# A change to a kernel

A Trainium2 kernel in raw Bass. Each change is traced through the code before it is run; then its result is given, and at the end why.

## The inputs

From the reference program:

~~~python
kernel_name = 'mk_sandwich_d2_jaxref_r8_a6b464'
~~~

The reference program's inputs, by name, type and shape:

~~~text
L0_attn_x: float32 [8, 256, 256]
L0_attn_Wq: float32 [256, 256]
L0_attn_Wk: float32 [256, 256]
L0_attn_Wv: float32 [256, 256]
L0_attn_Wo: float32 [256, 256]
L0_ffn_Wr: float32 [64, 256]
L0_ffn_router_bias: float32 [64]
L0_ffn_affinity: float32 [64, 4]
L0_ffn_te_W1: float32 [128, 256]
L0_ffn_te_b1: float32 [128]
L0_ffn_te_W2: float32 [4, 128]
L0_ffn_te_b2: float32 [4]
L0_ffn_Wg: float32 [64, 256, 64]
L0_ffn_Wu: float32 [64, 256, 64]
L0_ffn_Wd: float32 [64, 64, 256]
L0_ffn_Sg: float32 [2, 256, 256]
L0_ffn_Su: float32 [2, 256, 256]
L0_ffn_Sd: float32 [2, 256, 256]
L1_attn_Wq: float32 [128, 256]
L1_attn_Wk: float32 [128, 256]
L1_attn_Wv: float32 [256, 256]
L1_attn_Wog: float32 [256, 256]
L1_attn_Wig: float32 [8, 256]
L1_attn_big: float32 [8]
L1_attn_Wfg: float32 [8, 256]
L1_attn_bfg: float32 [8]
L1_attn_gamma: float32 [8, 32]
L1_attn_Wout: float32 [256, 256]
L1_ffn_w_gate: float32 [256, 1024]
L1_ffn_w_up: float32 [256, 1024]
L1_ffn_w_down: float32 [1024, 256]
~~~

## The kernel

This version passes the check below. Parts that the changes do not touch are left out, as marked.

~~~python
from contextlib import ExitStack
import numpy as np
import concourse.bass as bass
from concourse import mybir
ALU = mybir.AluOpType
ACT = mybir.ActivationFunctionType
AXX = mybir.AxisListType.X
F32 = mybir.dt.float32
F32R = mybir.dt.float32r
BF16 = mybir.dt.bfloat16
F16 = mybir.dt.float16
U32 = mybir.dt.uint32
P = 128
NB, T, D = 8, 256, 256
# ... lines 15 to 19 left out
H0, HD0 = 16, 16
# ... lines 21 to 44 left out
def build(nc, io, out):
    ctx = ExitStack()
    with ctx:
# ... lines 48 to 51 left out
        SS = ctx.enter_context(nc.psum_tensor("S", [P, 2048], F32))
        S = [SS[:, i * 512:(i + 1) * 512] for i in range(4)]
# ... lines 54 to 70 left out
        best0 = sb("best0", [P, H0, 3])
        onesr = sb("onesr", [P, 2, 2 * HD0])
# ... lines 73 to 86 left out
            def view(shape, dt=F32):
                n = int(np.prod(shape[1:]))
                words = n if dt in (F32, U32) else (n + 1) // 2
                v = arena[0:shape[0], at[0]:at[0] + words]
                at[0] += words
                assert at[0] * 4 <= nbytes, (name, at[0] * 4)
                if dt != F32:
                    v = v.bitcast(dt)
                if len(shape) == 3:
                    v = v.rearrange("p (a b) -> p a b", b=shape[2])
                if len(shape) == 4:
                    v = v.rearrange("p (a b c) -> p a b c", b=shape[2], c=shape[3])
                return v
# ... lines 100 to 102 left out
        view, rewind = views("attn_w", 29 * 1024)
        wq0 = view([P, KC, H0 * HD0])
        wk0 = view([P, KC, H0 * HD0])
# ... lines 106 to 111 left out
        rewind()
        comb = view([P, NT, E])
        rank = view([P, NT, E])
        rmask = view([P, NT, E])
        maskb = view([P, E, NT], BF16)
        maskt = rmask.rearrange("p i e -> p (i e)")[:, 0:NT * E // 2].bitcast(BF16).rearrange("p (i e) -> p i e", e=E)
        top = view([P, NT, 8])
        rZ = view([P, NT])
        rS = view([P, NT])
        rewind()
        values16 = view([P, E, NT], F16)
        view([P, NT, E])
        marks, mark = (view([P, E, NT], F16) for _ in range(2))
        rewind()
        ab = view([P, 4, 512])
        c1 = view([P, 1, 512], BF16)
        c2 = view([P, 2, 512], BF16)
        c3 = view([P, 3, 512], BF16)
        tallies = [view([P, 512], BF16) for _ in range(2)]
        rewind()
        view([P, NT, D])
        wr = view([P, KC, E])
        wq1 = view([P, KC, 256])
        wk1 = view([P, KC, 256])
        wv1 = view([P, KC, D])
        wog1 = view([P, KC, D])
        wo1 = view([P, KC, D])
        gam = view([P, KC])
        wgates = view([P, KC, 32 + H1])
        big = view([H1, 1])
        bfg = view([H1, 1])
        big15 = view([H1, 1])
        bfg15 = view([H1, 1])
        raw = sb("raw", [P, RING, BW])
        parts = sb("parts", [P, NI * 2 * BW + 4096], F32R)
        wpart = parts[:, 0:NSH * 2 * BW].rearrange("p (a k w) -> p a k w", a=NSH, k=2)
        hp = parts[:, NSH * 2 * BW:NSH * 2 * BW + 4096].rearrange("p (m k t) -> p m k t", m=4, k=2)
        sel1 = parts[:, NI * 2 * BW + 2048:NI * 2 * BW + 3072].rearrange("p (h t) -> p h t", h=H1)
        gA = parts[:, NI * 2 * BW + 3072:NI * 2 * BW + 3072 + T]
        words = [0]
        def in_parts(n):
            words[0] += 2 * KC * n
            return parts[:, words[0] - 2 * KC * n:words[0]].rearrange("p (k c w) -> p k c w", k=2, c=KC)
        wq_p, wk_p, wv_p, wo_p, xn_p, z_p = (in_parts(n) for n in (512, 512, D, D, T, T))
        qk_at = parts[:, NI * 2 * BW - 4096:]
        qm0, kh0, kl0 = (parts[:, 8192 + i * 2048:10240 + i * 2048].rearrange("p (b g t) -> p b g t", b=2, g=4)
                         for i in range(3))
        qh0, nmh, nm0, selc = (parts[:, 14336 + i * T:14592 + i * T] for i in range(4))
        q1, k1 = (qk_at[:, 4096 + i * 1024:4096 + (i + 1) * 1024].rearrange("p (k g t) -> p k g t", k=2, g=2)
                  for i in range(2))
        lastw = parts[:, 0:NI * 2 * BW].rearrange("p (n k w) -> p n k w", n=NI, k=2)
        hsp = parts[:, NI * 2 * BW:].rearrange("p (k j t) -> p k j t", k=2, j=4)
        te1 = sb("te1", [P, KC, P])
        te_b1 = sb("te_b1", [P, 1])
        te2 = sb("te2", [P, ND])
        te_b2 = sb("te_b2", [NB, ND])
        aff = sb("aff", [ND, E])
        rbias = sb("rbias", [P, E])
        lg_all = sb("lg_all", [P, NT, E])
        xmT = sb("xmT", [P, KC, NB])
        view, rewind = views("work", 42 * 1024)
# ... lines 173 to 179 stand in the diff
        zf = view([P, T])
        xn2T = view([P, KC, T])
        rewind()
        sgl = [view([P, 512]) for _ in range(2)]
        hf = [view([P, 512]) for _ in range(2)]
        rsel = view([P, NT, E])
        tdx = view([ND, NB, P])
        dom = view([P, NB, E])
        topi = view([P, NT, 8], U32)
        rmx = view([P, NT])
        row = view([P, NT, TOPK])
        row_sum = view([P, NT, TOPK])
        row_hi = view([P, NT, TOPK], F16)
        row_lo = view([P, NT, TOPK], F16)
        at_lo, at_hi = ([view([P, 4, XB * TOPK], F16).rearrange("p i (x k) -> p i x k", k=TOPK) for _ in range(2)]
                        for _ in range(2))
        nblk = view([P, E])
        upto = view([P, E])
        slot0 = view([P, E])
        past = view([P, E])
        ebcol = view([P, 1])
        shst = [view([P, 512]) for _ in range(2)]
        lg = lg_all[:]
        rewind()
        more_weights = view([P, 4, 512]).rearrange("p a b -> p (a b)")
        more_weights = [more_weights[:, 0:BW], more_weights[:, BW:2 * BW],
                        lg_all[:].rearrange("p i e -> p (i e)")[:, 0:BW]]
        xg = view([P, RING, 2 * D]).rearrange("p n (b d) -> p n b d", b=2)
        xT = view([P, 2, 2 * D]).rearrange("p n (b c t) -> p n b c t", b=2, c=KC)
        yflat = view([P, RING, 2 * D])
        ysb = yflat.rearrange("p n (b h d) -> p n b h d", b=2, h=2)
        gat1 = yflat.rearrange("p (t n) (k d) -> p t (n k) d", t=2, d=D)
        sgx = view([P, 2, 2 * P])
        hx = view([P, 2, 2 * P])
        sum1, tmp0 = sgx, hx
        rewind()
        view([P, 4, 512])
        tmp2 = view([P, 2, D])
        hb = view([P, 8, 512])
        rewind()
        view([P, 2, D])
        view([P, KC, T])
        view([P, 2, D])
        v1 = view([P, 2, H1, DV1 + 1])
        eo = view([P, 2, D])
        gi = view([H1, T])
        gf = view([H1, T])
        gls = view([H1, T])
        gF = view([H1, T])
        gm = view([H1, T])
        gAf = view([H1, T])
        gG = view([H1, T])
        ones1 = view([H1, T])
        gcol = view([P, 2, H1])
        em = view([P, 2, H1])
        dec = [view([P, 384]) for _ in range(2)]
        wt = [view([P, 384]) for _ in range(4)]
        den = view([P, 2, H1])
        hn = view([P, 2, D])
        hc = view([P, 2, D])
        sq = hn
# ... lines 241 to 258 left out
        names = """x_in x_more w_qk w_a w_te w_raw0 w_raw1 w_raw2 w_raw3 w_ffn w_c pool_c const_done
            ln_mv ln_rs
            a_xn a_xt a_xtc a_qk a_q a_k a_vps a_v a_sc a_mx a_nmx a_nmt a_nmh a_nm a_st a_exp a_cut a_pv a_zn a_ztc a_y
            a_wh a_wl a_xtl a_ztl a_yr a_xn2 a_x2t a_x2c a_xall a_xlo a_xm a_lg a_lgc
# ... lines 263 to 278 left out
        ln_at = {what: 3 * NB + i for i, what in enumerate(ln_order)}
# ... lines 280 to 290 left out
        def head_pairs(w):
            return w.rearrange("p c (n r e) -> p (c n) r e", r=2, e=HD0)
        def head_rows(w):
            return w.rearrange("p c (n e) -> p (c n) e", e=HD0)
        def twice(w):
            return head_rows(w).unsqueeze(2).to_broadcast([P, KC * H0, 2, HD0])
# ... lines 297 to 303 left out
        def _(sp):
# ... lines 305 to 354 left out
            for half in range(2):
                sp.wait_ge(s["e_dn"], XPAIR)
                if half:
                    sp.wait_ge(s["f_wl"], NSH + RING)
                sp.dma_start(raw[:], io["ffn"][half * RING:(half + 1) * RING].rearrange("n p w -> p n w")
# ... lines 360 to 371 left out
        def _(pool):
# ... lines 373 to 377 left out
            def causal(b, u):
                p = pt[(8 * b + u) % 6]
                pool.wait_ge(s["a_exp"], 8 * b + u + 1)
                for half in range(2):
                    diagonal = p[:, :, 2 * half * P:(2 * half + 1) * P]
# ... lines 383 to 399 left out
            for v in vpad:
# ... lines 401 to 407 left out
            pool.memset(onesr[:], 0.0)
# ... lines 409 to 413 left out
            for k in range(2):
                pool.memset(onesr[:, k, k * HD0:(k + 1) * HD0], 1.0)
# ... lines 416 to 517 left out
                    denominators(0, cp)
                    head_event(0, cp)
                    gathers(3)
                    continue
                ln_event(ln_at["out", b - 1], cp)
                if more:
                    gather_rows(b + 3, (2, 3))
                ln_event(ln_at["res", b - 1], cp)
                if more:
                    gather_rows(b + 3, (4,))
                if b + 2 < NB:
                    ln_event(ln_at["moe", b + 2], cp)
                denominators(b, cp)
                head_event(b, cp)
                if more:
                    gather_rows(b + 3, (5, 6, 7))
                    shared_row(b + 3)
            base += 4 * NB
            for i in range(STEPS + 4):
                u, n = divmod(i, NI)
                if i == 5:
                    ln_event(ln_at["out", NB - 1], cp)
                if i == 6:
                    ln_event(ln_at["res", NB - 1], cp)
                if i < STEPS and u and n in (5, 6):
                    ln_event(base + 2 * (u - 1) + n - 5, cp)
            ln_event(base + 2 * (NUNIT - 1), cp, 4)
        @block.scalar
        def _(act):
            def input_copy(b):
                act.wait_ge(s["a_xt"], b + 1)
                act.activation(xn_p[:, 0], halves(O), ACT.Copy).then_inc(s["a_xtc"], 1)
            def query_copies(b, g):
                act.wait_ge(s["a_qk"], 4 * b + g + 1)
                act.activation(qh0, O[:, 0:T], ACT.Copy)
                act.activation(kh0[:, b % 2, g, :], O[:, T:2 * T], ACT.Copy).then_inc(s["a_q"], 1)
            def maxima_copy(b):
                act.wait_ge(s["a_nmt"], b + 1)
                act.activation(nmh, Z[:, 0:T], ACT.Copy).then_inc(s["a_nmh"], 1)
            def exponentials(b, u):
                n = 8 * b + u
                act.wait_ge(s["a_st"], n + 1)
                if n >= 6:
                    act.wait_ge(s["a_pv"], (n - 6) // 4 + 1)
                at = 512 * turned_banks(b, u)
                act.activation(pt[n % 6], SS[:, at:at + 1024].rearrange("p (r x) -> p r x", r=2)[:, :, 0:384], ACT.Exp
                               ).then_inc(s["a_exp"], 1)
            def output_copy(b, c):
                act.wait_ge(s["a_zn"], 2 * b + c + 1)
                act.activation(z_p[:, 0, c, :], zf, ACT.Copy).then_inc(s["a_ztc"], 1)
            def next_input_copies(b):
                act.wait_ge(s["a_x2t"], b + 1)
                if b:
                    act.wait_ge(s["a_xm"], b)
                act.activation(xn2T, halves(O), ACT.Copy).then_inc(s["a_x2c"], 1)
                act.activation(xr[:, 0, :, b * T:(b + 1) * T], halves(O), ACT.Copy).then_inc(s["a_xall"], 1)
            def attention(i):
                now, nxt, prev = 0 <= i < NB, 0 <= i + 1 < NB, 0 <= i - 1 < NB
                if now:
                    maxima_copy(i)
                if nxt:
                    query_copies(i + 1, 1)
# ... lines 580 to 590 stand in the diff
                    if 0 <= i + 2 < NB and u == 6:
                        query_copies(i + 2, 0)
                    if now and u == 7:
                        output_copy(i, 0)
            act.wait_ge(s["w_qk"], 32)
            for w, wp, scale in ((wq0, wq_p, 0.25), (wk0, wk_p, 1.0)):
                act.activation(head_pairs(wp[:, 0]), twice(w), ACT.Copy, scale=scale).then_inc(s["a_wh"], 1)
            def high_weights(j):
                act.wait_ge(s[f"w_raw{j}"], 16)
                act.activation(wpart[:, j, 0, :], raw[:, j, :], ACT.Copy).then_inc(s["f_wh"], 1)
            for i in range(-2, NB + 2):
                attention(i)
                if i == -2:
                    act.wait_ge(s["w_a"], 48)
                    for w, wp in ((wv0, wv_p), (wo0, wo_p)):
                        act.activation(wp[:, 0], w, ACT.Copy).then_inc(s["a_wh"], 1)
                if i == NB - 1:
                    act.wait_ge(s["a_vps"], NB)
                    for j in range(NSH - 1):
                        high_weights(j)
            act.wait_ge(s["t_mm"], 1)
            act.wait_ge(s["w_te"], 96)
            act.activation(h1T[:], S[3][:, 0:NB], ACT.Gelu, bias=te_b1[:, 0:1], scale=1.0 / T).then_inc(s["t_act"], 1)
            high_weights(NSH - 1)
            def hidden_unit(n):
                act.wait_ge(s["f_g"], n + 1)
                if n >= 2:
                    act.wait_ge(s["f_h"], n - 1)
                act.activation(sgl[n % 2], S[n % 2][:], ACT.Silu).then_inc(s["f_sg"], 1)
                if n == 0:
                    act.wait_ge(s["t_vec"], 1)
                    act.activation(td[:], tl[:], ACT.Exp).then_inc(s["t_act"], 1)
                act.wait_ge(s["f_h"], n + 1)
                act.activation(hp[:, n % 4, 0, :], hf[n % 2], ACT.Copy).then_inc(s["f_hh"], 1)
            def shared_rows(q):
                act.wait_ge(s["f_blk"], q + 1)
                for k in (2 * q, 2 * q + 1):
                    if k >= 2:
                        act.wait_ge(s[f"sh_o{k % 2}"], 16 * (k // 2))
                    act.activation(shst[k % 2], (T0, T1, Z, O)[k % 4], ACT.Copy).then_inc(s["f_rows"], 1)
            def masks_by_tile():
                act.wait_ge(s["r_mask"], 1)
                act.activation(maskt, maskb.rearrange("p e i -> p i e"), ACT.Copy).then_inc(s["r_mask"], 1)
            def token_marks(c):
                act.wait_ge(s["r_hot"], 2 * c + 1)
                for i in range(4):
                    last = act.activation(at_hi[c % 2][:, i].rearrange("p x k -> p (x k)"),
                                          at_hi[c % 2][:, i].rearrange("p x k -> p (x k)"), ACT.Copy,
                                          scale=rowid[:, 4 * c + i, 0:1])
                last.then_inc(s["r_oh"], 1)
            for n in range(AHEAD):
                hidden_unit(n)
                if n == 5:
                    masks_by_tile()
                if n in (6, 10):
                    shared_rows((n - 6) // 4)
                if n == 10:
                    token_marks(0)
            for c in range(1, 4):
                token_marks(c)
            shared_rows(2)
            def expert_inputs(i):
# ... lines 653 to 761 left out
                if i % 4 == 0 and i:
                    act.wait_ge(s["d_cmp"], i // 4)
                act.activation(ab[:, i % 4, :], hb[:, i % 8, :], ACT.Abs).then_inc(s["d_abs"], 1)
            def high_hidden(i):
                act.wait_ge(s["d_hs"], i + 1)
                if i >= 4:
                    act.wait_ge(s["d_dn"], i - 3)
                act.activation(hsp[:, 0, i % 4, :], hb[:, i % 8, :], ACT.Copy).then_inc(s["d_hh"], 1)
            silu(0)
            for i in range(STEPS + 3):
                if i < STEPS:
                    magnitudes(i)
                if i >= 3 and i % 4 != 3:
                    high_hidden(i - 3)
                if i == 2:
                    head_rows_copy(NB)
                if i + 1 < STEPS:
                    silu(i + 1)
                if i == 9:
                    final_input_copy(NB - 1)
                if i >= 3 and i % 4 == 3:
                    high_hidden(i - 3)
            act.wait_ge(s["ln_rs"], LAST_LN)
            for t in range(2):
                last = act.activation(hb[:, 0, t * D:(t + 1) * D], LAST_ROWS[1][:, t * D:(t + 1) * D], ACT.Copy,
                                      scale=rstd[:, 2 + t:3 + t])
            last.then_inc(s["d_y"], 1)
        @block.tensor
        def _(pe):
            def transposes(src, bank):
                for t in range(2):
                    for c in range(KC):
                        last = pe.transpose(bank[:, c * T + t * P:c * T + (t + 1) * P], src[:, t, c * P:(c + 1) * P],
                                            ident[:])
                return last
            def project(dst, lhs, rhs, t):
                for c in range(KC):
                    last = pe.matmul(dst, lhs[:, c, t * P:(t + 1) * P], rhs[:, c, :], start=(c == 0), stop=(c == KC - 1))
                return last
            for n in ("a_xall", "c_xall"):
                pe.sem_inc(s[n], 1)
            def input_transposes(b):
                pe.wait_ge(s["a_xn"], b + 1)
                if b:
                    pe.wait_ge(s["a_q"], 4 * b)
                    pe.wait_ge(s["a_k"], 4 * b)
                transposes(xn, O).then_inc(s["a_xt"], 1)
            def three(dst, a, b, start, stop):
                pe.matmul(dst, a(0), b(0), start=start, stop=False, skip_group_check=True)
                pe.matmul(dst, a(0), b(1), start=False, stop=False, skip_group_check=True)
                return pe.matmul(dst, a(1), b(0), start=False, stop=stop, skip_group_check=True)
            def project_parts(dst, lhs, rhs, t):
                for c in range(KC):
                    last = three(dst, lambda k: lhs[:, k, c, t * P:(t + 1) * P], lambda k: rhs[:, k, c, :],
                                 c == 0, c == KC - 1)
                return last
            M = (SS[:, 0:1024], TT)
            def project_qk(b, g):
                if g == 0:
                    pe.wait_ge(s["a_xtl"], b + 1)
                else:
                    pe.wait_ge(s["a_q"], 4 * b + g)
# ... lines 824 to 829 stand in the diff
                    for c in range(KC):
                        last = three(O[:, o:o + T], lambda k: w[:, k, c, g * P:(g + 1) * P],
                                     lambda k: xn_p[:, k, c, :], c == 0, c == KC - 1)
                last.then_inc(s["a_qk"], 1)
            def project_v(b):
                pe.wait_ge(s["a_q"], 4 * b + 2)
# ... lines 836 to 843 stand in the diff
            def cover(dst, mask, n):
                pe.matmul(dst, identb[:], bc(mask[:].unsqueeze(1), [P, n, P]), start=True, stop=False,
                          skip_group_check=True)
            def diagonals(bank, mask):
                cover(bank[:, 0:512].rearrange("p (h t) -> p h t", t=T)[:, :, 0:P], mask, 2)
            def scores(nb, b, u):
                if nb is not None:
                    pe.wait_ge(s["a_k"], 4 * nb + (u ^ 1) // 2 + 1)
                    if 8 * nb + u >= 2:
                        pe.wait_ge(s["a_mx"], 8 * nb + u - 1)
                if nb is not None:
                    for r in range(2):
                        diagonals(M[u % 2][:, r * 512:(r + 1) * 512], mask_ts)
                def plain(r, late):
                    g, j = (u ^ 1) // 2, 2 * ((u ^ 1) % 2) + r
                    rows = slice(32 * j, 32 * j + 32)
                    bank = M[u % 2][:, r * 512:(r + 1) * 512]
                    dst, to, fro = (bank[:, P:3 * P], slice(P, T), slice(0, T))
                    if not late:
                        dst, to, fro = bank[:, 0:P], slice(0, P), slice(0, P)
                    return pe.matmul(dst, qm0[rows, nb % 2, g, to], kh0[rows, nb % 2, g, fro], start=False, stop=True,
                                     skip_group_check=True)
                def turned(r, half, k):
                    g, j = u // 2, 2 * (u % 2) + r
                    rows = slice(32 * j, 32 * j + 32)
                    side = (kh0, kl0)[k][rows, b % 2, g, half * P:(half + 1) * P] if k < 2 else                         bc(selc[rows, 2 * u + r:2 * u + r + 1], [32, P])
                    top = (qm0[rows, b % 2, g, :] if k < 2 else nm0[rows, :])[:, half * P:T]
                    bank = S[turned_banks(b, u) + r]
                    return pe.matmul(bank[:, 2 * half * P:(2 + half) * P], side, top,
                                     start=k == 0 and half == 0, stop=k == 2,
                                     skip_group_check=True)
                for late in (True, False):
                    if nb is not None:
                        for r in range(2):
                            last = plain(r, late)
                if nb is not None:
                    last.then_inc(s["a_sc"], 1)
                if b is not None:
                    if u == 0:
                        pe.wait_ge(s["a_nm"], b + 1)
                    pe.wait_ge(s["a_exp"], 8 * b + u - (b == NB - 1 and u > 0))
                    if b == NB - 1 and u == 1:
                        pe.wait_ge(s["a_mx"], 8 * NB)
                    for k in range(3):
                        for half in range(2):
                            for r in range(2):
                                last = turned(r, half, k)
                    last.then_inc(s["a_st"], 1)
            def maxima_rows(b):
                pe.wait_ge(s["a_nmx"], b + 1)
                if b:
                    pe.wait_ge(s["a_zn"], 2 * b - 1)
                for t in range(2):
                    last = pe.transpose(Z[:, t * P:(t + 1) * P], nmx[:, t, :], ident[:])
                last.then_inc(s["a_nmt"], 1)
            def values(b, c):
                pe.wait_ge(s["a_cut"], 8 * b + 4 * c + 4)
                pe.wait_ge(s["a_v"], b + 1)
                if c and b + 1 < NB:
                    pe.wait_ge(s["a_nm"], b + 2)
                elif c:
                    pe.wait_ge(s["a_zn"], 2 * b + 1)
                elif b:
                    pe.wait_ge(s["a_yr"], b)
                for r in range(2):
                    for half in range(2):
# ... lines 910 to 916 stand in the diff
                last.then_inc(s["a_pv"], 1)
            def project_out(b):
                pe.wait_ge(s["a_ztl"], 2 * b + 2)
                if b == 0:
                    pe.wait_ge(s["a_wl"], 4)
                for t in range(2):
                    last = project_parts(Z[:, t * D:(t + 1) * D], z_p, wo_p, t)
# ... lines 924 to 929 stand in the diff
                    pe.wait_ge(s["a_k"], last_group)
                else:
                    pe.wait_ge(s["a_lgc"], b)
                transposes(xn_all[:, 2 * b:2 * b + 2, :], O).then_inc(s["a_x2t"], 1)
            def router_logits(b):
                pe.wait_ge(s["a_xall"], b + 2)
                if b == 0:
                    pe.wait_ge(s["w_a"], 48)
                if b + 3 < NB:
                    pe.wait_ge(s["a_q"], 4 * (b + 3) + 3)
                    pe.wait_ge(s["a_k"], 4 * (b + 3) + 3)
                for t in range(2):
                    last = project(O[:, t * E:(t + 1) * E], xn2T, wr, t)
                last.then_inc(s["a_lg"], 1)
            def attention(i):
                now, nxt, prev = 0 <= i < NB, 0 <= i + 1 < NB, 0 <= i - 1 < NB
                if now:
                    maxima_rows(i)
# ... lines 948 to 961 stand in the diff
                        router_logits(i - 2)
                    if 0 <= i + 2 < NB and u == 5:
                        input_transposes(i + 2)
                    if now and u == 5:
                        values(i, 0)
                    if 0 <= i + 2 < NB and u == 6:
                        project_qk(i + 2, 0)
                if 0 <= i + 2 < NB:
                    project_qk(i + 2, 1)
            input_transposes(0)
            pe.wait_ge(s["a_wl"], 2)
            project_qk(0, 0)
            project_qk(0, 1)
            pe.wait_ge(s["const_done"], 1)
            for i in range(-1, NB + 2):
                attention(i)
            pe.wait_ge(s["a_exp"], 8 * NB)
            pe.wait_ge(s["a_mx"], 8 * NB)
            pe.wait_ge(s["a_lgc"], NB)
            pe.wait_ge(s["a_xm"], NB)
            pe.wait_ge(s["w_te"], 96)
            for c in range(KC):
                last = pe.matmul(S[3][:, 0:NB], te1[:, c, :], xmT[:, c, :], start=(c == 0), stop=(c == KC - 1))
            last.then_inc(s["t_mm"], 1)
            def task_logits():
                pe.wait_ge(s["t_act"], 1)
                pe.matmul(S[3][0:NB, 0:ND], h1T[:], te2[:], start=True, stop=True).then_inc(s["t_mm"], 1)
            def task_rows():
                pe.wait_ge(s["t_vec"], 2)
                pe.transpose(S[3][0:ND, 0:NB], td[:], ident[0:NB, 0:NB]).then_inc(s["t_mm"], 1)
            def domains():
                pe.wait_ge(s["t_vec"], 3)
                for i in range(NB):
                    last = pe.matmul(S[3][:, i * E:(i + 1) * E], tdx[:, i, :], aff[:], start=True, stop=True)
                last.then_inc(s["t_mm"], 1)
            def expert_counts():
                pe.wait_ge(s["r_mask"], 2)
                for i in range(NT):
                    last = pe.matmul(S[3][:, 0:E], onesb[:], maskt[:, i, :], start=(i == 0), stop=(i == NT - 1))
                last.then_inc(s["r_tot"], 1)
            def ranks(k):
                pe.wait_ge(s["r_used"], k + 1)
                ranks_of = S[3][:].rearrange("p (i e) -> p i e", e=E)
                for j in range(8 * k + 8):
                    n = min(8, 8 * k + 7 - j)
                    if j >= 8 * k:
                        last = pe.matmul(ranks_of[:, j - 8 * k, :], cumb[:], maskt[:, j, :], start=(j == 0), stop=(n == 0),
                                         skip_group_check=True)
                    if n:
                        pe.matmul(ranks_of[:, 8 - n:8, :], onesb[:], bc(maskt[:, j:j + 1, :], [P, n, E]),
                                  start=(k == 1 and j == 0), stop=False, skip_group_check=True)
                last.then_inc(s["r_tot"], 1)
            def block_table():
                pe.wait_ge(s["r_ebc"], 1)
                pe.wait_ge(s["r_used"], 3)
                pe.transpose(S[3][0:1, 0:XB], ebcol, ident[:]).then_inc(s["r_ebT"], 1)
            def block_rows(c):
                pe.wait_ge(s["r_oh"], c + 1)
                pe.wait_ge(s["r_hot"], 2 * c + 2)
                if c == 0:
                    pe.wait_ge(s["r_eb"], 1)
# ... lines 1023 to 1027 left out
            pe.wait_ge(s["a_xall"], NB + 1)
# ... lines 1029 to 1110 left out
            def expert_down(i):
# ... lines 1112 to 1114 left out
                for b in range(2):
                    for half in range(2):
                        r0, o = 64 * half, b * EW + 2 * P
                        last = pe.matmul(Y[i % 2][:, half * 512 + b * P:half * 512 + (b + 1) * P],
# ... lines 1119 to 1264 left out
                if i == 0:
                    pe.wait_ge(s["c_hv"], NB)
                if i == NI:
                    pe.wait_ge(s["c_xall"], NB + 1)
                if n == 0 and u >= 2:
                    pe.wait_ge(s["d_x"], u - 1)
                rows_down((u + 1) % 2, lambda k: hsp[:, k, n % 4, :], lambda k: lastw[:, n, k, 2 * KC * P:BW],
                          n == 0, n == NI - 1).then_inc(s["d_dn"], 1)
            for i in range(STEPS + 5):
                if 2 <= i < STEPS:
                    hidden(i)
                if i == 2:
                    head_rows(NB)
                if i == 4:
                    output_rows(NB)
                if i == 9:
                    final_input_transposes(NB - 1)
                if i >= 5:
                    down2(i - 5)
        @block.vector
        def _(dve):
            def ln_stats(srcs, event, ch):
                ln_moments(srcs, ch)
                dve.wait_ge(s["ln_rs"], event + 1)
            def ln_moments(srcs, ch):
                for t, src in enumerate(srcs):
                    last = dve.bn_stats(st[:, t, :], src)
                ch(last)
                for t in range(2):
                    last = dve.bn_aggr(mv[:, t, :], st[:, t, :])
                last.then_inc(s["ln_mv"], 1)
            def ln_apply(dsts, srcs):
                for t, (dst, src) in enumerate(zip(dsts, srcs)):
                    last = dve.tensor_scalar(dst, src, mv[:, t, 0:1], rstd[:, t:t + 1], ALU.subtract, ALU.mult)
                return last
            def tile(i):
                return x_sb[:, bass.ds(i, 1), :].squeeze(1)
            ch = Chain(dve, s["cha"])
            ln_count = [0]
            def moments(srcs):
                ln_count[0] += 1
                ln_moments(srcs, ch)
            def moments_ready():
                dve.wait_ge(s["ln_rs"], ln_count[0])
            def input_stats(b):
                if b == 1:
                    dve.wait_ge(s["x_more"], 16)
                moments([tile(2 * b + t) for t in range(2)])
            def input_norm(b):
                moments_ready()
                if b:
                    dve.wait_ge(s["a_xt"], b)
                ln_apply([xn[:, t, :] for t in range(2)], [tile(2 * b + t) for t in range(2)]).then_inc(s["a_xn"], 1)
            def input_low(b):
                dve.wait_ge(s["a_xtc"], b + 1)
                dve.tensor_tensor(xn_p[:, 1], halves(O), xn_p[:, 0], ALU.subtract).then_inc(s["a_xtl"], 1)
            def key_copies(b, g):
                dve.wait_ge(s["a_q"], 4 * b + g + 1)
                dve.scalar_tensor_tensor(qm0[:, b % 2, g, :], qh0, negm[:, 0:1], O[:, 0:T], ALU.mult, ALU.add)
                dve.tensor_tensor(kl0[:, b % 2, g, :], O[:, T:2 * T], kh0[:, b % 2, g, :], ALU.subtract
                                  ).then_inc(s["a_k"], 1)
            def value_copy(b):
# ... lines 1327 to 1333 stand in the diff
                h = 2 * (u ^ 1)
                pair = (SS[:, 0:1024], TT[:])[u % 2].rearrange("p (r x) -> p r x", r=2)
                dve.wait_ge(s["a_sc"], 8 * b + u + 1)
                dve.tensor_reduce(best0[:, h:h + 2, :], pair[:, :, 0:3 * P].rearrange("p r (k x) -> p r k x", x=P), AXX,
                                  ALU.max, negate=True).then_inc(s["a_mx"], 1)
            def spread_maxima(b):
                dve.wait_ge(s["a_mx"], 8 * b + 8)
                ch(dve.tensor_tensor(best0[:, :, 1], best0[:, :, 1], best0[:, :, 2], ALU.min))
                dve.tensor_copy(nmx.rearrange("p t (n h) -> p t n h", h=H0),
                                bc(best0[:, :, 0:2].rearrange("p h t -> p t h").unsqueeze(2), [P, 2, P // H0, H0])
                                ).then_inc(s["a_nmx"], 1)
            def maxima_low(b):
                dve.wait_ge(s["a_nmh"], b + 1)
                dve.scalar_tensor_tensor(nm0, nmh, negm[:, 0:1], Z[:, 0:T], ALU.mult, ALU.add).then_inc(s["a_nm"], 1)
            def normalise(b, c):
                dve.wait_ge(s["a_pv"], 2 * b + c + 1)
                ch(dve.reciprocal(rinv, Z[:, T:2 * T]))
                dve.tensor_tensor(zf, rinv, Z[:, 0:T], ALU.mult).then_inc(s["a_zn"], 1)
            def output_low(b, c):
                dve.wait_ge(s["a_ztc"], 2 * b + c + 1)
                dve.tensor_tensor(z_p[:, 1, c, :], zf, z_p[:, 0, c, :], ALU.subtract).then_inc(s["a_ztl"], 1)
            def output_stats(b):
                dve.wait_ge(s["a_y"], b + 1)
                moments([Z[:, t * D:(t + 1) * D] for t in range(2)])
            def output_norm(b):
                moments_ready()
                ch(ln_apply([tmp[:, t, :] for t in range(2)], [Z[:, t * D:(t + 1) * D] for t in range(2)]))
                dve.sem_inc(s["a_yr"], 1)
            def residual(b):
                both = x_sb[:, 2 * b:2 * b + 2, :]
                ch(dve.tensor_tensor(both, both, tmp, ALU.add))
                moments([tile(2 * b + t) for t in range(2)])
            def next_input_norm(b):
                moments_ready()
                ln_apply([xn_all[:, 2 * b + t, :] for t in range(2)], [tile(2 * b + t) for t in range(2)]
                         ).then_inc(s["a_xn2"], 1)
            def next_input_low(b):
                dve.wait_ge(s["a_x2c"], b + 1)
                dve.tensor_reduce(xmT[:, :, b:b + 1], xn2T, AXX, ALU.add).then_inc(s["a_xm"], 1)
                dve.wait_ge(s["a_xall"], b + 2)
                dve.tensor_tensor(xr[:, 1, :, b * T:(b + 1) * T], xn2T, xr[:, 0, :, b * T:(b + 1) * T],
                                  ALU.subtract).then_inc(s["a_xlo"], 1)
            def router_copy(b):
                dve.wait_ge(s["a_lg"], b + 1)
                dve.tensor_copy(lg_all[:, 2 * b:2 * b + 2, :],
                                O[:, 0:2 * E].rearrange("p (t e) -> p t e", e=E)).then_inc(s["a_lgc"], 1)
            def attention(i):
                now, nxt, prev = 0 <= i < NB, 0 <= i + 1 < NB, 0 <= i - 1 < NB
                if now:
                    maxima_low(i)
                if nxt:
                    key_copies(i + 1, 1)
                for u in range(8):
                    if nxt:
# ... lines 1388 to 1401 stand in the diff
                        router_copy(i - 2)
                    if prev and u == 4:
                        output_norm(i - 1)
                    if nxt and u == 4:
                        key_copies(i + 1, 3)
                    if prev and u == 4:
                        residual(i - 1)
                    if prev and u == 5:
                        next_input_norm(i - 1)
                    if 0 <= i + 2 < NB and u == 5:
                        input_low(i + 2)
                    if now and u == 5:
                        normalise(i, 0)
                    if 0 <= i - 2 < NB and u == 2:
                        next_input_low(i - 2)
                    if 0 <= i + 2 < NB and u == 6:
                        key_copies(i + 2, 0)
                    if 0 <= i + 3 < NB and u == 6:
                        input_stats(i + 3)
                if nxt:
                    spread_maxima(i + 1)
                if now:
                    output_low(i, 0)
            dve.wait_ge(s["pool_c"], 2)
            ch(dve.tensor_reduce(negm[:], ident[:].rearrange("p (j r h) -> p j r h", r=2, h=HD0)[:, :, 1, :],
                                 mybir.AxisListType.XY, ALU.add))
            ch(dve.tensor_scalar(negm[:], negm[:], -1.0, None, ALU.mult))
            ch(dve.tensor_reduce(rinv[:, 0:H0], ident[:].rearrange("p (n h) -> p h n", h=H0), AXX, ALU.add))
            ch(dve.tensor_copy(selc[:, 0:H0], rinv[:, 0:H0]))
            dve.wait_ge(s["x_in"], 16)
            input_stats(0)
            input_norm(0)
            dve.wait_ge(s["w_qk"], 32)
            for i, (w, wp, scale) in enumerate(((wq0, wq_p, 0.25), (wk0, wk_p, 1.0))):
                dve.wait_ge(s["a_wh"], i + 1)
                for r in range(2):
                    last = dve.scalar_tensor_tensor(head_pairs(wp[:, 1])[:, :, r, :], head_rows(w), scale,
                                                    head_pairs(wp[:, 0])[:, :, r, :], ALU.mult, ALU.subtract)
                last.then_inc(s["a_wl"], 1)
            for i in range(-2, NB + 2):
                attention(i)
                if i == -2:
                    dve.wait_ge(s["w_a"], 48)
                    for k, (w, wp) in enumerate(((wv0, wv_p), (wo0, wo_p))):
                        dve.wait_ge(s["a_wh"], k + 3)
                        dve.tensor_tensor(wp[:, 1], w, wp[:, 0], ALU.subtract).then_inc(s["a_wl"], 1)
                    dve.wait_ge(s["const_done"], 1)
            assert ln_count[0] == 3 * NB
            chr_ = ch
            def task_softmax():
                dve.wait_ge(s["w_te"], 96)
                dve.wait_ge(s["t_mm"], 2)
                chr_(dve.tensor_tensor(tl[:], S[3][0:NB, 0:ND], te_b2[:], ALU.add))
                chr_(dve.tensor_reduce(tm[:], tl[:], AXX, ALU.max, negate=True))
                dve.tensor_scalar(tl[:], tl[:], tm[:, 0:1], None, ALU.add).then_inc(s["t_vec"], 1)
            def task_weights():
                dve.wait_ge(s["t_act"], 2)
                chr_(dve.tensor_reduce(tm[:], td[:], AXX, ALU.add))
                chr_(dve.reciprocal(tm[:], tm[:]))
                dve.tensor_scalar(td[:], td[:], tm[:, 0:1], None, ALU.mult).then_inc(s["t_vec"], 1)
            def task_copies():
                dve.wait_ge(s["t_mm"], 3)
# ... lines 1464 to 1642 left out
            for i in range(XPAIR + 1):
                if i < XPAIR:
# ... lines 1645 to 1647 left out
                    for half in range(2):
                        last = dve.tensor_tensor(hx[64 * half:64 * half + 64, i % 2, :], sgx[64:128, i % 2, :],
# ... lines 1650 to 1952 left out
~~~

## The check

Each version is built for the chip and then run in the instruction-level simulator with its race detector on. The run must end, and the outputs must be finite and agree with the reference within bounds. A version can fail by a data race, a semaphore race, a deadlock, NaN or inf, wrong values, a read of memory that it has not written, or a refusal by the build. The simulator fills memory that was never written with NaN and refuses most reads of bytes that still belong to an earlier tile.

## Change 1, to the kernel above

~~~diff
--- before.py
+++ after.py
@@ -173,7 +173,7 @@
         xn = view([P, 2, D])
         xnT = view([P, KC, T])
         tmp = view([P, 2, D])
-        vpad = [view([P, 2, H0, 2 * HD0]) for _ in range(2)]
+        vpad = [view([P, 2, H0, 2 * HD0]) for _ in range(3)]
         pt = [view([P, 2, 384]) for _ in range(6)]
         nmx = view([P, 2, P])
         rinv = view([P, T])
@@ -580,11 +580,11 @@
                 for u in range(8):
                     if now:
                         exponentials(i, u)
-                    if 0 <= i - 2 < NB and u == 0:
+                    if 0 <= i - 2 < NB and u == 1:
                         next_input_copies(i - 2)
                     if nxt and u in (2, 4):
                         query_copies(i + 1, u // 2 + 1)
-                    if prev and u == 1:
+                    if prev and u == 2:
                         output_copy(i - 1, 1)
                     if 0 <= i + 2 < NB and u == 5:
                         input_copy(i + 2)
@@ -824,6 +824,8 @@
                     pe.wait_ge(s["a_k"], 4 * b + g)
                 if g == 2:
                     pe.wait_ge(s["a_v"], b + 1)
+                    if b >= 3:
+                        pe.wait_ge(s["a_xall"], b - 1)
                 if g == 3 and b >= 3:
                     pe.wait_ge(s["a_lgc"], b - 2)
                 for w, o in ((wq_p, 0), (wk_p, T)):
@@ -836,8 +838,6 @@
                 pe.wait_ge(s["a_k"], 4 * b + 2)
                 if b == 0:
                     pe.wait_ge(s["a_wl"], 3)
-                if b >= 3:
-                    pe.wait_ge(s["a_xall"], b - 1)
                 for t in range(2):
                     last = project_parts(O[:, t * D:(t + 1) * D], xn_p, wv_p, t)
                 last.then_inc(s["a_vps"], 1)
@@ -910,7 +910,7 @@
                         for what in range(2):
                             for u in range(4):
                                 p = pt[(8 * b + 4 * c + u) % 6][:, r, (2 * half) * P:(2 + half) * P]
-                                side = onesr[:, r, :] if what else vpad[b % 2][:, half, 8 * c + 2 * u + r, :]
+                                side = onesr[:, r, :] if what else vpad[b % 3][:, half, 8 * c + 2 * u + r, :]
                                 last = pe.matmul(Z[32 * u:32 * u + 32, what * T + half * P:(what + 1) * T], side, p,
                                                  start=(r == 0 and half == 0 and what == 0), stop=True,
                                                  skip_group_check=True)
@@ -924,6 +924,8 @@
                 last.then_inc(s["a_y"], 1)
             def next_input_transposes(b):
                 pe.wait_ge(s["a_xn2"], b + 1)
+                if b + 3 < NB:
+                    pe.wait_ge(s["a_v"], b + 4)
                 if b + 2 < NB:
                     last_group = 4 * (b + 3) + 2 if b + 3 < NB else 4 * NB
                     pe.wait_ge(s["a_q"], last_group)
@@ -948,14 +950,14 @@
                 for u in range(8):
                     if nxt or now:
                         scores(i + 1 if nxt else None, i if now else None, u)
-                    if 0 <= i - 2 < NB and u == 0:
+                    if nxt and u == 0:
+                        project_v(i + 1)
+                    if 0 <= i - 2 < NB and u == 1:
                         next_input_transposes(i - 2)
-                    if prev and u == 0:
+                    if prev and u == 1:
                         values(i - 1, 1)
                     if nxt and u in (2, 4):
                         project_qk(i + 1, u // 2 + 1)
-                    if nxt and u == 1:
-                        project_v(i + 1)
                     if prev and u == 3:
                         project_out(i - 1)
                     if 0 <= i - 2 < NB and u == 3:
@@ -1327,7 +1329,7 @@
                 dve.wait_ge(s["a_vps"], b + 1)
                 for k in range(2):
                     last = dve.tensor_copy(
-                        vpad[b % 2][:, :, k::2, k * HD0:(k + 1) * HD0].rearrange("p t h e -> p (t h) e"),
+                        vpad[b % 3][:, :, k::2, k * HD0:(k + 1) * HD0].rearrange("p t h e -> p (t h) e"),
                         O[:].rearrange("p (t h r e) -> p (t h) r e", t=2, r=2, e=HD0)[:, :, k, :])
                 last.then_inc(s["a_v"], 1)
             def maxima(b, u):
@@ -1388,14 +1390,14 @@
                         maxima(i + 1, u)
                     if 1 <= i + 2 < NB and u == 0:
                         input_norm(i + 2)
-                    if prev and u == 0:
+                    if nxt and u == 0:
+                        value_copy(i + 1)
+                    if prev and u == 1:
                         normalise(i - 1, 1)
                     if nxt and u == 2:
                         key_copies(i + 1, 2)
-                    if prev and u == 1:
+                    if prev and u == 2:
                         output_low(i - 1, 1)
-                    if nxt and u == 1:
-                        value_copy(i + 1)
                     if prev and u == 3:
                         output_stats(i - 1)
                     if 0 <= i - 2 < NB and u == 3:
~~~

### Trace

**Step 1. The hunks.**
- `vpad` grows from 2 to 3 views in the "work" arena, so `pt`, `nmx`, `rinv`, `zf` and `xn2T` shift.
- ACT: `next_input_copies(i - 2)` moves from u 0 to 1 (reads `O`, writes `xn2T`, `xr`). `output_copy(i - 1, 1)` moves from 1 to 2 (`zf`, `z_p`).
- `project_qk`, g == 2: gains `a_xall >= b - 1` for b >= 3. `project_v` loses it.
- `values`: index `vpad[b % 3]`.
- `next_input_transposes`: gains `a_v >= b + 4` if b + 3 < NB.
- PE: `project_v(i + 1)` moves to u 0; `next_input_transposes(i - 2)` and `values(i - 1, 1)` move to u 1.
- `value_copy`: index `vpad[b % 3]`.
- DVE: `value_copy(i + 1)` moves to u 0, `normalise(i - 1, 1)` to u 1, `output_low(i - 1, 1)` to u 2.

**Step 2. Space.** In words: `xn`, `xnT`, `tmp` 3 × 512 = 1536; `vpad` 3 × 1024 = 3072; `pt` 6 × 768 = 4608; `nmx`, `rinv`, `zf` 768; `xn2T` 512. The total is 10496 words = 41984 bytes, and the limit is 42 × 1024 = 43008. The assert holds with 1024 bytes left.

**Step 3. Is the third `vpad` zeroed before use?** `value_copy` fills only one 16-column half of each head's 32, and `values` reads all 32. The Pool code says `for v in vpad:`, which visits all three. Its body is left out, so how it signals is unseen. DVE waits `const_done` after attention(-2), and the first `value_copy` is at i = -1. A list loop needs no new name, and the printed waits ask only for a value of 1.

**Step 4. `vpad` reuse.** In attention(i), DVE writes slot (i+1)%3 at u 0. At i = 2 that is slot 0, last read by `values(0, 1)`, which PE issued in attention(1) at u 1. DVE ran `normalise(0, 1)` in attention(1) and waited `a_pv >= 2` there. Meanwhile batch 1 (slot 1) still awaits its second half and batch 2 holds slot 2, so the slots are disjoint. With two slots, batches 3 and 1 would have collided; modulo 3 parts them. At i = 6, batch 7 takes slot 1, last held by batch 4; `normalise(4, 1)` ran in attention(5).

**Step 5. Bank `O`, middle trip i = 3.** Up to u 5 the PE order is `project_v(4)`, `next_input_transposes(1)`, `project_qk(4, 2)`, `router_logits(1)`, `project_qk(4, 3)`, `input_transposes(5)`.
- `project_v(4)`: waits `a_q >= 18`, `a_k >= 18`, so both readers of `project_qk(4, 1)` are done. Was the lost `a_xall` wait needed? The x2 transposes of batch 1 now come after it, and those of batch 0 were covered by `a_xall` before `project_qk(3, 2)`.
- `next_input_transposes(1)`: waits `a_v >= 5`, which is `value_copy(4)` complete, the only reader of the v projection.
- `project_qk(4, 2)`: waits `a_xall >= 3`. PE's initial `sem_inc` gives 1, batches 0 and 1 give 3. The second ACT read of `O` carries that increment, and the first precedes it in the queue.
- `router_logits(1)`: waits `a_q >= 19`, `a_k >= 19`; `project_qk(4, 3)` waits `a_lgc >= 2`.
Each change of writer in the bank is closed by a completion count.

**Step 6. `O` at the ends.** At i = -1, 0, 1 there is no x2 transpose, and b = 0, 1, 2 skips the new wait. At i = 2, b = 3: `a_xall >= 2` is batch 0. At i = 6: x2 batch 4 waits `a_v >= 8`, reached by `value_copy(7)` at u 0. At i = 7, batch 5 has no `a_v` wait, but `project_qk(7, 2)` had waited `a_v >= 8`, and `last_group` is 32 for both counters. Batches 6 and 7 wait `a_lgc`. No `project_v` is left there.

**Step 7. Bank `Z` and `zf`.** `values(i-1, 1)` waits `a_nm >= i + 1`, so `maxima_rows(i)` has been read out. For b = 7 it waits `a_zn >= 15`. `project_out` at u 3 waits `a_ztl >= 2b + 2`; the move of `output_low` to DVE u 2 delays this but still issues it before `output_stats` at u 3. Could `normalise(i-1, 1)` overwrite `zf` while ACT reads half 0? `output_low(i-1, 0)` at the end of attention(i-1) waits `a_ztc` for that copy. `normalise(i, 0)` at u 5 follows `output_low(i-1, 1)`, which waited on ACT's copy. The reciprocal still passes through `ch` before its result is read.

**Step 8. `pt` depth and deadlock.** `exponentials(i, 2)` has n = 8i + 2 and waits `a_pv >= 2i`, which is `values(i-1, 1)`, now issued at PE u 1. Does PE need that exponential first? Scores at u 1 wait `a_exp >= 8i + 1`, only exponential 0. The x2 transposes wait `a_v`, whose copy waits `a_vps` from PE u 0 and stands behind maxima 0 and `input_norm(i + 2)`. So exponentials 0 and 1 fill the two free slots of six, and the third waits on work already released.

**Step 9. Remaining queue orders.** ACT u 1 waits `a_x2t`, issued after scores 1; PE u 2 needs exponential 1, queued earlier on ACT. `project_qk(i+1, 2)` waits `a_xall` from ACT u 1, before ACT's own `a_qk` wait at u 2. DVE u 1 needs `a_pv = 2i` from PE u 1; PE's scores 2 need only maxima 0. DVE u 2 waits `a_q`, then `a_ztc`, in the order in which ACT queues them. `next_input_low` needs `a_x2c`, `a_xall` from ACT u 1. No cycle appears. One new dependence is that scores 2 now stand behind `input_norm(i+2)`, so behind the `ln_rs` event for `input_stats` of the previous u 6. Where that event stands among the `causal` calls is left out.

**Step 10. Shifted aliases.** `xn2T` now covers words 9984 to 10495, under later views. Before later work, PE waits `a_exp`, `a_mx`, `a_lgc` and `a_xm` and then increments `t_mm`. `router_copy(7)` follows both DVE reads of `xn2T` and the PE read by `router_logits(7)`. ACT waits `t_mm` before its post-attention views, and DVE itself waited `a_pv = 16`. The `a_vps >= NB` wait before `high_weights` still follows the query copies of batch 7, so `wq_p` to `wv_p` are free.

**Step 11. Operands.** Shapes and engines are unchanged. The Trainium skill's PSUM page asks for semaphore guards by bank and quadrant; step 5 shows them for `O`.

**Step 12. Weighing.** The riskiest new access is the x2 transposes' write to `O` right after the value projection, closed by `pe.wait_ge(s["a_v"], b + 4)`; next is `vpad` reuse, closed by `normalise`'s `a_pv` wait. The waits that moved match the operations that moved. The remaining doubt is the unseen Pool order and the unseen memset signalling. The forecast is that the version passes.

Verdict before the run: it passes the check (chance of passing: 88 in 100).

### Result

The version passed the check.

## Why change 1 passed

A near version failed with a data race:

~~~text
RaceCondition: Single-core race (core 0)
WRITE(work) without proper synchronization with prior op READ(work) which is PE instruction #433, but this WRITE is only synchronized with PE instructions through #414.
Prior Instruction I-5342 :  PE Matmult wait:S[a_nm]>=2 out=[dt.float32@ZO_set:[[1024, 32], [1, 256]]] in=[dt.float32@work_set+6656:[[10752, 128], [1, 256]], dt.float32@work_set+1792:[[10752, 128], [1, 32]]] start_tensor_calc=True stop_tensor_calc=True tile_size=(128, 32) tile_position=(0, 0) 
Current Instruction I-10918 : DVE TensorCopy wait:S[a_vps]>=3 out=[dt.float32@work_set+1536:[[10752, 128], [64, 16], [1, 16]]] in=[dt.float32@ZO_set+512:[[1024, 128], [32, 16], [1, 16]]] 
~~~

From that version to this one:

~~~diff
--- before.py
+++ after.py
@@ -174,5 +174,5 @@
         xnT = view([P, KC, T])
         tmp = view([P, 2, D])
-        vpad = [view([P, 2, H0, 2 * HD0]) for _ in range(2)]
+        vpad = [view([P, 2, H0, 2 * HD0]) for _ in range(3)]
         pt = [view([P, 2, 384]) for _ in range(6)]
         nmx = view([P, 2, P])
@@ -911,5 +911,5 @@
                             for u in range(4):
                                 p = pt[(8 * b + 4 * c + u) % 6][:, r, (2 * half) * P:(2 + half) * P]
-                                side = onesr[:, r, :] if what else vpad[b % 2][:, half, 8 * c + 2 * u + r, :]
+                                side = onesr[:, r, :] if what else vpad[b % 3][:, half, 8 * c + 2 * u + r, :]
                                 last = pe.matmul(Z[32 * u:32 * u + 32, what * T + half * P:(what + 1) * T], side, p,
                                                  start=(r == 0 and half == 0 and what == 0), stop=True,
@@ -1330,5 +1330,5 @@
                 for k in range(2):
                     last = dve.tensor_copy(
-                        vpad[b % 2][:, :, k::2, k * HD0:(k + 1) * HD0].rearrange("p t h e -> p (t h) e"),
+                        vpad[b % 3][:, :, k::2, k * HD0:(k + 1) * HD0].rearrange("p t h e -> p (t h) e"),
                         O[:].rearrange("p (t h r e) -> p (t h) r e", t=2, r=2, e=HD0)[:, :, k, :])
                 last.then_inc(s["a_v"], 1)
~~~

The easiest place to break is reuse of `vpad`. The change puts `value_copy(i + 1)` at u 0 on DVE, ahead of `normalise(i - 1, 1)` at u 1, whose wait on `a_pv` is what tells DVE that `values(i - 1, 1)` has finished reading.

The near version kept two slots. At i = 1, `value_copy(2)`, the copy with `wait:S[a_vps]>=3`, wrote slot 0. `values(0, 1)`, the matmul with `wait:S[a_nm]>=2`, still read it at work+1792: slot 0 starts at word 1536, and head 8 lies 8 × 32 = 256 words further. DVE had then waited only for `a_pv` 1, in `normalise(0, 0)`. The message says the same: the read is PE #433, and the write is synchronized only through #414.

With `vpad[b % 3]`, `value_copy(2)` writes slot 2. Slot 0 is next written by `value_copy(3)` at i = 2, after `normalise(0, 1)` at i = 1 has waited for `a_pv` 2. Writer and reader changed their index together, and the arena assert holds at 41984 of 43008 bytes.

In the passing kernel before the change, two slots were enough because `normalise(i - 1, 1)` at u 0 preceded `value_copy(i + 1)` at u 1. The rule comes from the message and the printed waits.

On a chip. No chip run of this version is shown, and a pass in the simulator leaves that open.

The trace in hindsight. The forecast was right. Step 4 decided it: it traced slot reuse to the `a_pv` wait and said that two slots would collide, which the near run shows for batches 0 and 2.

Step 8 is false at one trip: "Scores at u 1 wait `a_exp >= 8i + 1`"; at i = 7 the code subtracts 1, so the count is 56. Step 9's "PE u 2 needs exponential 1" is false at the same trip: the count there is 57, which is exponential 0. Step 9 is false in "PE's scores 2 need only maxima 0": they also wait for `a_k` 4(i + 1) + 2 and for `a_exp`. The key copies and exponentials behind those counts are queued earlier, so no cycle follows.

Steps 3 and 9 left the memset signalling and the place of the `ln_rs` event on left-out Pool lines; the pass settles both in the simulator only.

To carry over. When a buffer's writer moves ahead of the instruction whose wait told that engine the old reader was done, find the last wait still before the write and count whether the number of slots reaches back to it.
